# A change to a kernel

A Trainium2 kernel in raw Bass. Each change is traced through the code before it is run; then its result is given, and at the end why.

## The inputs

From the reference program:

~~~python
kernel_name = 'mk_adaln_d2_jaxref_r8_f7acf5'
~~~

The reference program's inputs, by name, type and shape:

~~~text
L0_attn_x: float32 [2, 1024, 256]
L0_attn_Wq: float32 [256, 256]
L0_attn_bq: float32 [256]
L0_attn_Wk: float32 [256, 256]
L0_attn_bk: float32 [256]
L0_attn_Wv: float32 [256, 256]
L0_attn_bv: float32 [256]
L0_ffn_gate_w: float32 [64, 256]
L0_ffn_gu_w: float32 [64, 128, 256]
L0_ffn_dp_w: float32 [64, 256, 64]
L0_ffn_sh_gate_w: float32 [64, 256]
L0_ffn_sh_up_w: float32 [64, 256]
L0_ffn_sh_down_w: float32 [256, 64]
L0_ffn_sh_gate1_w: float32 [1, 256]
L0_c: float32 [2, 256]
L0_wmod: float32 [256, 1536]
L1_attn_W_query: float32 [256, 256]
L1_attn_W_key: float32 [256, 256]
L1_attn_W_value: float32 [256, 256]
L1_attn_W_out: float32 [256, 256]
L1_attn_b_out: float32 [256]
L1_ffn_W_q: float32 [256, 128]
L1_ffn_keys: float32 [2, 64, 64]
L1_ffn_down_embed: float32 [512, 256]
L1_ffn_up_embed: float32 [512, 256]
L1_ffn_gate_w: float32 [256, 1024]
L1_ffn_up_w: float32 [256, 1024]
L1_ffn_down_w: float32 [1024, 256]
L1_c: float32 [2, 256]
L1_wmod: float32 [256, 1536]
~~~

## The kernel

This version passes the check below. Parts that the changes do not touch are left out, as marked.

~~~python
from contextlib import ExitStack
import concourse.bass as bass
from concourse import mybir
F32 = mybir.dt.float32
F32R = mybir.dt.float32r
BF16 = mybir.dt.bfloat16
U32 = mybir.dt.uint32
ALU = mybir.AluOpType
ACT = mybir.ActivationFunctionType
AX = mybir.AxisListType
P = 128
BATCH, SEQ, D = 2, 1024, 256
T = BATCH * SEQ
NT = T // P
TB = SEQ // P
KC = D // P
GW = 512
NG = T // GW
GB = SEQ // GW
# ... lines 20 to 22 left out
HEADS, HD = 16, 16
INTER = 1024
PAIRS1 = INTER // P
R1, NKEY, NEXP = 128, 64, 512
NA = NEXP // NKEY
SA, CA_, GA, SB_, CB, GB_ = range(6)
CXR = 32 + HD
MASKED = -1.0e30
REPLACED = -3.0e38
C_ID, C_MS, C_MT, C_BLK, C_IOTA, C_RANK, C_SEL, C_SELR = 0, 128, 256, 384, 392, 456, 464, 976
C_N = 1104
def bc(ap, axis, n):
    v = ap.unsqueeze(axis)
    shape = list(v.shape)
    shape[axis] = n
    return v.to_broadcast(shape)
class Tick:
    def __init__(self, sem):
        self.sem, self.n = sem, 0
# ... lines 42 to 47 left out
def build(nc, a):
    ctx = ExitStack()
    held = []
    def sem(name):
        held.append(nc.alloc_semaphore(name=name))
        return held[-1]
    def recycle(since):
        nc.clear_and_free_semaphores(held[since:])
        del held[since:]
        nc.all_engine_barrier()
    def sb(stack, name, shape, dt=F32):
        return stack.enter_context(nc.sbuf_tensor(name, shape, dt))
    with ctx:
        wt_dram = nc.dram_tensor("router_weights_t", (2 * PAIRS0, T), F32, kind="Internal").ap()
        qk_dram = nc.dram_tensor("qk_parts", (2, 3, BATCH * D, SEQ), BF16, kind="Internal").ap()
        ctx_dram = nc.dram_tensor("context_t", (BATCH * HEADS * CXR, SEQ), F32, kind="Internal").ap()
        rz_dram = nc.dram_tensor("inverse_sums", (BATCH * HEADS, SEQ), F32, kind="Internal").ap()
        ps = ctx.enter_context(nc.psum_tensor("ps", [P, 8, GW], F32))
        consts = sb(ctx, "consts", [P, C_N])
        cbf = sb(ctx, "cbf", [P, 384], BF16)
        x_tok = sb(ctx, "x_tok", [P, NT, D])
        h_t = sb(ctx, "h_t", [P, KC, T])
        h_hi = sb(ctx, "h_hi", [P, KC, T], F32R)
        h_lo = sb(ctx, "h_lo", [P, KC, T], F32R)
        xn = sb(ctx, "xn", [P, NT, D])
# ... lines 73 to 76 left out
        half = sb(ctx, "minus_half", [P, NT])
        cond = sb(ctx, "cond", [P, 2, KC, BATCH])
        csilu = sb(ctx, "csilu", [P, 2, KC, BATCH])
        modc = sb(ctx, "modc", [P, 2, 12, BATCH])
        gtmp = sb(ctx, "gtmp", [P, 2, 2, 2, KC, BATCH])
        ident = consts[:, C_ID:C_ID + P]
# ... lines 83 to 86 left out
        def mod_col(layer, which, c, b):
            return modc[:, layer, which * KC + c, b:b + 1]
        s_var, s_rstd, s_half = sem("ln_var"), sem("ln_rstd"), sem("ln_half")
        def ln_pool(pool, ln, groups=range(NG)):
            for g in groups:
                pool.wait_ge(s_var, ln * NG + g + 1)
                nc.gpsimd.tensor_tensor(rstd[:, 4 * g:4 * g + 4], veps[:, 4 * g:4 * g + 4], half[:, 4 * g:4 * g + 4],
                                        ALU.pow).then_inc(s_rstd, 1)
# ... lines 95 to 103 left out
        def ln_rows(dve, g, ready, ln):
            dve.wait_ge(s_rstd, ln * NG + g + 1)
            for t in range(4 * g, 4 * g + 4):
                last = nc.vector.tensor_scalar(xn[:, t, :], x_tok[:, t, :], mv[:, t, 0:1], rstd[:, t:t + 1],
                                               ALU.subtract, ALU.mult)
            last.then_inc(ready, 1)
        def ln_transposes(g, bank):
            for c in range(KC):
                for j in range(4):
                    last = nc.tensor.transpose(ps[:, bank + c, j * P:(j + 1) * P],
                                               xn[:, 4 * g + j, c * P:(c + 1) * P], ident)
            return last
        def ln_modulate(layer, shift, scale, g, bank):
            for c in range(KC):
                last = nc.scalar.activation(h_t[:, c, g * GW:(g + 1) * GW], ps[:, bank + c, :], ACT.Identity,
                                            bias=mod_col(layer, shift, c, g // GB),
                                            scale=mod_col(layer, scale, c, g // GB))
            return last
        def high_h(layer, shift, scale, g, bank):
            for c in range(KC):
                last = nc.scalar.activation(h_hi[:, c, g * GW:(g + 1) * GW], ps[:, bank + c, :], ACT.Identity,
                                            bias=mod_col(layer, shift, c, g // GB),
                                            scale=mod_col(layer, scale, c, g // GB))
            return last
# ... lines 128 to 131 left out
        def chain(name, engine):
            tick = Tick(sem(name))
            def link(ins):
                tick.inc(ins)
                engine.wait_ge(tick.sem, tick.n)
            return link
# ... lines 138 to 158 left out
        kept = len(held)
        with ExitStack() as st:
# ... lines 161 to 175 left out
            rz = sb(st, "rz", [P, NT])
# ... lines 177 to 181 left out
            s_csilu, s_crep, s_modp, s_modd, s_ln, s_lnt, s_h = [sem(n) for n in
                ("a_csilu", "a_crep", "a_modp", "a_modd", "a_ln", "a_lnt", "a_h")]
            s_proj, s_pev_a, s_pev_d, s_cb = [sem(n) for n in ("a_proj", "a_pev_act", "a_pev_dve", "a_cb")]
            with nc.Block() as block:
# ... lines 186 to 202 left out
                def _(act):
                    act.wait_ge(s_cond, 16)
                    nc.scalar.activation(csilu[:, :, :, :], cond[:, :, :, :], ACT.Silu).then_inc(s_csilu, 1)
                    act.wait_ge(s_modd, 1)
                    act.wait_ge(s_bias, 48)
                    for g in range(NG):
                        act.wait_ge(s_lnt, g + 1)
                        ln_modulate(0, SA, CA_, g, 0).then_inc(s_h, 1)
                        for m in range(KC):
                            act.wait_ge(s_proj, 6 * g + m + 1)
                            nc.scalar.activation(qt[:, m, g * GW:(g + 1) * GW], ps[:, 2 + m, :], ACT.Identity,
                                                 bias=bqk[:, 0, m:m + 1]).then_inc(s_pev_a, 1)
# ... lines 215 to 249 left out
                def _(pool):
                    nc.gpsimd.memset(half[:, :], -0.5).then_inc(s_half, 1)
                    pool.wait_ge(s_half, 1)
                    ln_pool(pool, 0)
# ... lines 254 to 297 left out
            with nc.Block() as block:
                @block.tensor
                def _(pe):
# ... lines 301 to 317 left out
                    for t in range(NT):
# ... lines 319 to 322 left out
                        for j in range(i + 1):
                            if j == 0 and t:
                                pe.wait_ge(s_ptd, t)
                            if j == 4:
                                last.then_inc(s_pt, 1)
                                done = len([u for u in hi_blocks if u < t])
# ... lines 329 to 386 left out
        with ExitStack() as st:
# ... lines 388 to 398 left out
            s_gw, s_ln, s_lnt, s_h, s_hhi, s_lg, s_lgc, s_lev, s_exd, s_w, s_wtp, s_wte, s_wst = [sem(n) for n in
# ... lines 400 to 402 left out
                def _(sp):
                    sp.dma_start(gw[:, :, :], a["gate0"].rearrange("(k p) e -> p k e", p=P)).then_inc(s_gw, 16)
                    sp.wait_ge(s_wte, NG)
                    sp.dma_start(wt_dram, wt[:, :]).then_inc(s_wst, 16)
                    sp.wait_ge(s_wst, 16)
                @block.scalar
                def _(act):
                    for g in range(NG):
                        act.wait_ge(s_lnt, g + 1)
                        ln_modulate(0, SB_, CB, g, 2 * (g % 2)).then_inc(s_h, 1)
                        high_h(0, SB_, CB, g, 2 * (g % 2)).then_inc(s_hhi, 1)
                        act.wait_ge(s_lg, g + 1)
                        nc.scalar.copy(lg[:, 4 * g:4 * g + 4, :],
                                       ps[:, 4 + g % 2, 0:4 * (E0 + 2)].rearrange("p (t e) -> p t e", t=4))\
                            .then_inc(s_lgc, 1)
                    for t in range(NT):
                        act.wait_ge(s_lev, 1)
                        last = nc.scalar.activation(ex[:, t, :], lg[:, t, 0:E0], ACT.Exp, bias=ntop[:, t:t + 1])
                    nc.scalar.activation(esg[:, :], lg[:, :, E0], ACT.Exp, scale=-1.0).then_inc(s_exd, 1)
# ... lines 422 to 452 left out
                def _(pool):
                    ln_pool(pool, 1, range(2))
                    for g in range(NG):
                        if g + 2 < NG:
                            ln_pool(pool, 1, (g + 2,))
                        low_h(pool, g, s_hhi)
# ... lines 459 to 484 left out
        def ffn(tag, layer, pairs, w_ap, weighted, side=None):
            with ExitStack() as st:
                S = lambda n: sem(f"{tag}_{n}")
# ... lines 488 to 498 left out
                out_t = sb(st, f"{tag}_out", [P, KC, SEQ])
                raw_in = [S(f"raw{i}") for i in range(3)]
                wb_in = [S(f"wb{i}") for i in range(3)]
                s_whi, s_wlo, s_gu, s_silu, s_t, s_int, s_ihi, s_ilo, s_dn, s_acc, s_tr, s_add = [S(n) for n in
# ... lines 503 to 514 left out
                with nc.Block() as block:
                    @block.sync
                    def _(sp):
                        def load(b, q, slot):
# ... lines 519 to 524 left out
                            if weighted:
# ... lines 526 to 530 left out
                                rows = wt_dram[bass.ds(rows_at, 2), b * SEQ:(b + 1) * SEQ]
# ... lines 532 to 660 left out
                    def _(dve):
# ... lines 662 to 665 left out
                        def step(b, u, s):
# ... lines 667 to 669 left out
                            nc.vector.tensor_tensor(prod[:, s % 3, :], sg[:, s % 3, :], ps[:, 2 * (s % 2) + 1, :],
                                                    ALU.mult).then_inc(s_t, 1)
                            if not isinstance(u, int) or u >= 1:
                                inter_lo(b, u + (-1), (s - 1) % 6)
                        def add_back(b):
                            for t in range(TB):
                                dve.wait_ge(s_tr, b * TB + t + 1)
                                nc.vector.tensor_tensor(x_tok[:, b * TB + t, :], ps[:, 4 + t % 4, 0:D],
                                                        x_tok[:, b * TB + t, :], ALU.add).then_inc(s_add, 1)
# ... lines 679 to 696 left out
                    def _(pool):
# ... lines 698 to 701 left out
                        def weigh(b, u, s, loads):
# ... lines 703 to 707 left out
                            nc.gpsimd.tensor_tensor(inter[:, s % 3, :], prod[:, s % 3, :],
                                                    wbc[:, s // 2, (s % 2) * GW:(s % 2 + 1) * GW],
                                                    ALU.mult).then_inc(s_int, 1)
# ... lines 711 to 715 left out
                        for b in range(BATCH):
# ... lines 717 to 724 left out
                                        if weighted:
                                            weigh(b, it * 6 + s, s % 6,
                                                  it * 16 + 16 * (b * n_slot[(s // 2) % 3] + s // 6 + 1))
                            for u in range(HEAD + 6 * loops, units):
# ... lines 729 to 734 stand in the diff
          with ExitStack() as st:
            wqkv = sb(st, "wqkv1", [P, 3, KC, D])
            wmod = sb(st, "wmod1", [P, KC, 6 * D])
            part1 = sb(st, "part1", [P, 4, GW], BF16)
# ... lines 739 to 741 left out
            s_wmod, s_w, s_modp, s_modd, s_ln, s_lnt, s_h, s_proj, s_p1, s_p3, s_v = [sem(n) for n in
                ("e_wmod", "e_w", "e_modp", "e_modd", "e_ln", "e_lnt", "e_h", "e_proj", "e_p1", "e_p3", "e_v")]
            s_sts = [sem(f"e_st{i}") for i in range(4)]
            s_gap = sem("e_gap")
            NJ = 4 * NG
            with nc.Block() as block:
                @block.sync
                def _(sp):
                    sp.dma_start(wmod[:, :, :], a["wmod1"].rearrange("(k p) n -> p k n", p=P)).then_inc(s_wmod, 16)
                    for n, w in enumerate(("wq1", "wk1", "wv1")):
                        sp.dma_start(wqkv[:, n], a[w].rearrange("(k p) n -> p k n", p=P)).then_inc(s_w, 16)
                    for j in range(NJ):
                        g, w, m = j // 4, (j // 2) % 2, j % 2
                        b, col = g // GB, (g % GB) * GW
                        sp.wait_ge(s_p3, j + 1)
                        for n, part in enumerate((part1, part2, part3)):
                            sp.dma_start(qk_dram[w, n, b * D + m * P:b * D + (m + 1) * P, col:col + GW],
                                         part[:, j % 4, :]).then_inc(s_sts[j % 4], 16)
                    for i in range(4):
                        sp.wait_ge(s_sts[i], 48 * (NJ // 4))
                @block.scalar
                def _(act):
                    act.wait_ge(s_modd, 1)
                    for g in range(NG):
                        act.wait_ge(s_lnt, g + 1)
                        ln_modulate(1, SA, CA_, g, 0).then_inc(s_h, 1)
                        for j in range(4 * g, 4 * g + 4):
                            act.wait_ge(s_proj, 6 * g + j % 4 + 1)
                            if j >= 4:
                                act.wait_ge(s_sts[j % 4], 48 * (j // 4))
                            nc.scalar.copy(part1[:, j % 4, :], ps[:, 2 + j % 4, :]).then_inc(s_p1, 1)
# ... lines 773 to 804 left out
                def _(pool):
                    ln_pool(pool, 2)
                    gap = vs[:, :, :, HD:32].rearrange("p u t d -> p (u t) d")
                    nc.gpsimd.memset(gap.bitcast(F32), 0.0).then_inc(s_gap, 1)
                    nc.gpsimd.memset(ones[:, :], 1.0).then_inc(s_gap, 1)
                    pool.wait_ge(s_gap, 2)
                    nc.gpsimd.tensor_copy(gap[:, :, 0], ones[:, :])
# ... lines 812 to 840 left out
          with ExitStack() as st:
            NU = BATCH * HEADS
            NS = 4
            KR = 6 * HD
            KM = KR + 3 * TB
            tiles = [(0, j) for j in range(4)] + [(1, j) for j in range(8)]
            NTI = len(tiles)
            RING = 6
# ... lines 849 to 851 left out
            LAG = 5
# ... lines 853 to 865 left out
            qk_in = [sem(f"f_qk{i}") for i in range(NS)]
            s_init, s_v, s_si, s_mx, s_mp, s_row, s_st, s_exp, s_av, s_cx, s_hia, s_hid, s_lop, s_lod, s_dch = [
                sem(f"f_{n}") for n in ("init", "v", "s", "mx", "mp", "row", "st", "exp", "av", "cx", "hi_act",
                                        "hi_dve", "lo_pool", "lo_dve", "dve")]
            s_cst = [sem("f_cst0"), sem("f_cst1")]
            s_seen = sem("f_seen")
# ... lines 872 to 884 left out
            with nc.Block() as block:
                @block.sync
                def _(sp):
                    def load(u, slot, used):
                        row = u * HD if isinstance(u, int) else sp.snap(u * HD)
                        if used is not None:
                            sp.wait_ge(s_st, used)
                        for r, n in ((0, 3), (3 * HD, 2), (5 * HD, 1)):
                            sp.dma_start(qs[r:r + n * HD, slot, :],
                                         qk_dram[0, 0:n, bass.ds(row, HD), :]).then_inc(qk_in[slot], 16)
                            sp.dma_start(ks[r:r + n * HD, slot, :],
                                         bc(qk_dram[1, 3 - n, bass.ds(row, HD), :], 0, n)).then_inc(qk_in[slot], 16)
                    def store(u, par, count):
                        row = u * CXR if isinstance(u, int) else sp.snap(u * CXR)
                        sp.wait_ge(s_cx, count)
                        sp.sem_inc(s_seen, 1)
                        sp.dma_start(ctx_dram[bass.ds(row, CXR), :], cx[:, par, :]).then_inc(s_cst[par], 16)
                    sp.wait_ge(s_init, 2)
                    for u in range(4):
                        load(u, u, None)
                    store(0, 0, 2)
                    with sp.Fori(0, (NU - 4) // 4) as it:
# ... lines 907 to 914 stand in the diff
                def _(pool):
                    nc.gpsimd.memset(ks[:, :, :], 1.0).then_inc(s_init, 1)
                    nc.gpsimd.memset(qs[:, :, :], 0.0).then_inc(s_init, 1)
                    nc.gpsimd.memset(mparts[:, :], 0.0).then_inc(s_init, 1)
                    def values(u, slot):
                        at = u if isinstance(u, int) else pool.snap(u)
                        if not isinstance(u, int):
                            pool.wait_ge(s_av, u * NTI - NTI)
                        nc.gpsimd.tensor_copy(vnow[:, slot, :, :],
                                              vs[:, bass.ds(at, 1), :, :].rearrange("p a t d -> p (a t) d"))\
# ... lines 925 to 942 left out
                def _(pe):
                    def s_item(w, u, sl, i):
                        half = (w * (TB + 1) + i) % 2
# ... lines 946 to 998 left out
                    def unit(u, s):
                        for n in range(NTI):
# ... lines 1001 to 1004 left out
                            at = before(u, n, LAG)
# ... lines 1006 to 1021 left out
                def _(act):
# ... lines 1023 to 1027 left out
                    def high(u, n):
# ... lines 1029 to 1035 left out
                    def unit(u, s):
                        for n in range(NTI):
                            w = width(n)
                            act.wait_ge(s_st, u * NTI + (n + 1))
                            at = before(u, n, RING)
                            if at:
                                act.wait_ge(*lo_count(*at))
                            nc.scalar.activation(ptile[:, n % RING, 0:w], ps[:, 4 + n % 2, 0:w], ACT.Exp,
                                                 scale=HD ** -0.5).then_inc(s_exp, 1)
                            at = before(u, n, 1)
# ... lines 1046 to 1059 left out
                def _(dve):
# ... lines 1061 to 1063 left out
                    def maxima(w, u, i):
                        half = (w * (TB + 1) + i) % 2
# ... lines 1066 to 1083 left out
                    def max_rows(w, u):
                        half = (w * (TB + 1) + TB) % 2
                        dve.wait_ge(s_si, u * (TB + 1) + (TB + 1))
                        rows = slice(KR, KM)
                        nc.vector.tensor_tensor(qs[rows, w % NS, :].rearrange("p (i q) -> p i q", i=TB),
                                                bc(ps[rows, 2 * half, 0:64].bitcast(BF16), 1, TB),
                                                bc(blk[rows, :], 2, P), ALU.mult).then_inc(s_row, 1)
                    def high(u, n):
# ... lines 1092 to 1098 left out
                    def low(u, n):
# ... lines 1100 to 1111 left out
                    def unit(u, s):
                        for n in range(NTI):
                            for v, i in ITEMS[n]:
                                if i < TB and (not isinstance(u, int) or u + v < NU):
                                    maxima((s + v) % 4, u + v, i)
                            if n == TB - EARLY and (not isinstance(u, int) or u + 1 < NU):
                                minus_max((s + 1) % 4, u + 1)
                            if n == 7 and (not isinstance(u, int) or u + 1 < NU):
                                max_rows((s + 1) % 4, u + 1)
                            at = before(u, n, 1)
                            if at:
                                high(*at)
                            at = before(u, n, 2)
                            if at:
                                low(*at)
                    unit(0, 0)
                    with dve.Fori(0, (NU - 4) // 4) as it:
                        for s in range(4):
# ... lines 1130 to 1313 stand in the diff
                ids = sb(mid, "ids", [P, NT, 2, TOPK], U32)
                idf = sb(mid, "idf", [P, NT, 2, TOPK])
                ctop = sb(mid, "ctop", [P, NT, TOPK])
                cntj = sb(mid, "cntj", [P, NT, TOPK])
# ... lines 1318 to 1323 left out
                eq = sb(mid, "eq", [P, NKEY, TOPK])
                iota = consts[:, C_IOTA:C_IOTA + NKEY]
                rank = consts[:, C_RANK:C_RANK + TOPK]
                s_cd, s_ce, s_zd, s_lz = [sem(f"i_{n}") for n in ("cd", "ce", "zd", "lz")]
                routing = Tick(sem("i_routing"))
# ... lines 1329 to 1336 left out
                def route_dve(dve, k):
                    def link(ins):
                        routing.inc(ins)
                        dve.wait_ge(routing.sem, routing.n)
# ... lines 1341 to 1382 left out
                    elif k < RANKS + NT:
# ... lines 1384 to 1388 left out
                        if t == NT - 1:
# ... lines 1390 to 1392 left out
                            nc.vector.tensor_reduce(zc[:, :], rowp[:, :, :], AX.X, ALU.add).then_inc(s_zd, 1)
                    elif k == RANKS + NT:
                        dve.wait_ge(s_zd, 1)
                        nc.vector.reciprocal(rzc[:, :], zc[:, :])
                        link(nc.vector.tensor_scalar(far[:, :, :], idf[:, :, 0, :], float(NA), None, ALU.is_ge))
                        link(nc.vector.tensor_tensor(far[:, :, :], far[:, :, :], rowp[:, :, :], ALU.mult))
                        link(nc.vector.tensor_reduce(far_s[:, :], far[:, :, :], AX.X, ALU.add))
                        nc.vector.tensor_tensor(us[:, :, NA + NKEY], far_s[:, :], rzc[:, :], ALU.mult)
                    elif k == RANKS + NT + 1:
                        nc.vector.tensor_tensor(us[:, :, NA:NA + NKEY], rt[:, :, 1, :], bc(srt[:, :, 1, 0], 2, NKEY),
                                                ALU.subtract)
                        link(nc.vector.tensor_tensor(us[:, :, 0:NA], rt[:, :, 0, 0:NA], bc(srt[:, :, 0, 0], 2, NA),
                                                     ALU.subtract))
                        dve.wait_ge(s_lz, 1)
                        nc.vector.tensor_tensor(us[:, :, 0:NA], us[:, :, 0:NA], bc(lnz[:, :], 2, NA),
                                                ALU.subtract).then_inc(s_u, 1)
                ffn("i", 1, PAIRS1, a["mlp"], False, (route_act, route_dve))
            with ExitStack() as st:
# ... lines 1411 to 1413 left out
                sel = sb(st, "sel_r", [P, SELW], F32R)
                de_hi, de_lo = [sb(st, n, [P, KC, NEXP], F32R) for n in ("de_hi", "de_lo")]
                ue_hi, ue_lo = [sb(st, n, [P, NEXP // P, D], F32R) for n in ("ue_hi", "ue_lo")]
                us_hi, us_lo = [sb(st, n, [NA + NKEY + 1, T], F32R) for n in ("us_t_hi", "us_t_lo")]
# ... lines 1418 to 1425 stand in the diff
                s_selr, s_whi, s_wlo, s_ut, s_uhi, s_ulo, s_ex, s_px, s_pe, s_far = [sem(f"j_{n}") for n in
                    ("selr", "whi", "wlo", "ut", "uhi", "ulo", "ex", "px", "pe", "far")]
                s_sc, s_silu, s_cf, s_chi, s_clo, s_up, s_oe, s_tr, s_add, s_store = [sem(f"j_{n}") for n in
                    ("sc", "silu", "cf", "chi", "clo", "up", "oe", "tr", "add", "store")]
                ROWS = NA + NKEY + 1
                with nc.Block() as block:
                    @block.sync
                    def _(sp):
                        for t in range(NT):
                            sp.wait_ge(s_add, t + 1)
                            sp.dma_start(a["out"][t // TB, (t % TB) * P:(t % TB + 1) * P, :], x_tok[:, t, :])\
                                .then_inc(s_store, 16)
                        sp.wait_ge(s_store, 16 * NT)
                    @block.scalar
                    def _(act):
                        for n in range(NT // 2):
                            act.wait_ge(s_ut, n + 1)
                            nc.scalar.copy(us_hi[:, n * 256:(n + 1) * 256].rearrange("p (s h) -> p h s", h=2),
# ... lines 1444 to 1450 left out
                        def high(u):
# ... lines 1452 to 1454 left out
                            nc.scalar.copy(c_hi[:, u % 3, :], coef[:, u % 3, :]).then_inc(s_chi, 1)
                        for u in range(units):
                            act.wait_ge(s_sc, u + 1)
                            if u >= 2:
                                act.wait_ge(s_cf, u - 1)
                            nc.scalar.activation(score[:, u % 2, :], ps[:, u % 2, :], ACT.Silu).then_inc(s_silu, 1)
                            if u:
                                high(u - 1)
                        high(units - 1)
                    @block.gpsimd
                    def _(pool):
                        pool.wait_ge(s_emb, 32)
                        nc.gpsimd.tensor_copy(de_hi[:, :, :], de[:, :, :]).then_inc(s_whi, 1)
                        nc.gpsimd.tensor_copy(ue_hi[:, :, :], ue[:, :, :]).then_inc(s_whi, 1)
                        pool.wait_ge(s_whi, 2)
                        nc.gpsimd.tensor_tensor(de_lo[:, :, :], de[:, :, :], de_hi[:, :, :].bitcast(F32),
                                                ALU.subtract).then_inc(s_wlo, 1)
                        nc.gpsimd.tensor_tensor(ue_lo[:, :, :], ue[:, :, :], ue_hi[:, :, :].bitcast(F32),
                                                ALU.subtract).then_inc(s_wlo, 1)
                    @block.vector
                    def _(dve):
                        link = chain("j_dve", dve)
                        nc.vector.tensor_copy(sel[:, :], consts[:, C_SEL:C_SEL + SELW]).then_inc(s_selr, 1)
                        for n in range(NT // 2):
# ... lines 1479 to 1481 left out
                            nc.vector.tensor_copy(view(ud_t[:, cols]),
                                                  ps[0:NA + NKEY, 2 * (n % 2) + 1, 0:256]
# ... lines 1484 to 1488 left out
                        for j in range(units):
                            g, e = divmod(j, NE)
# ... lines 1491 to 1500 left out
                        def low(u):
# ... lines 1502 to 1504 left out
                        def finish(g):
                            dve.wait_ge(s_up, NE * (g + 1))
                            for c in range(KC):
                                nc.vector.tensor_scalar(out_t[:, c, g * GW:(g + 1) * GW], ps[:, 2 + 2 * (g % 2) + c, :],
                                                        mod_col(1, GB_, c, g // GB), None, ALU.mult).then_inc(s_oe, 1)
                        def add(g):
                            for t in range(4 * g, 4 * g + 4):
                                dve.wait_ge(s_tr, t + 1)
                                nc.vector.tensor_tensor(x_tok[:, t, :], ps[:, 6 + t % 2, 0:D], x_tok[:, t, :],
                                                        ALU.add).then_inc(s_add, 1)
                        for u in range(units):
# ... lines 1516 to 1519 left out
                            nc.vector.tensor_tensor(coef[:, u % 3, :], score[:, u % 2, :],
                                                    pexp[:, e, g * GW:(g + 1) * GW], ALU.mult).then_inc(s_cf, 1)
# ... lines 1522 to 1656 left out
~~~

## The check

Each version is built for the chip and then run in the instruction-level simulator with its race detector on. The run must end, and the outputs must be finite and agree with the reference within bounds. A version can fail by a data race, a semaphore race, a deadlock, NaN or inf, wrong values, a read of memory that it has not written, or a refusal by the build. The simulator fills memory that was never written with NaN and refuses most reads of bytes that still belong to an earlier tile.

## Change 1, to the kernel above

~~~diff
--- before.py
+++ after.py
@@ -729,6 +729,29 @@
                                 straight(b, u)
         ffn("d", 0, PAIRS0, a["moe"], True)
         recycle(kept)
+        cxt0, cxl0 = h_t[:, :, SEQ:], h_t[:, :, 0:SEQ]
+        rzb0 = sb(ctx, "rzb0", [P, KC, SEQ])
+        z128 = sb(ctx, "z128", [P, BATCH, P])
+        rz128 = sb(ctx, "rz128", [P, BATCH, P])
+        wo = sb(ctx, "wo", [P, KC, D])
+        bo = sb(ctx, "bo", [P, KC])
+        s_wo, s_z0, s_rz0, s_rst0, s_c0, s_rzb0 = [sem(f"f_{n}") for n in ("wo", "z0", "rz0", "rst0", "ctx0", "rzb0")]
+        def load_sums(sp, b, ready):
+            rows = ctx_dram.rearrange("(u r) n -> u r n", r=CXR)[b * HEADS:(b + 1) * HEADS, HD, :]
+            sp.dma_start(z128[:, b, :], rows.rearrange("u (a n) -> u a n", a=P // HEADS)).then_inc(ready, 16)
+        def load_context(sp, b, high, low, ready):
+            rows = ctx_dram.rearrange("(u r) n -> u r n", r=CXR)
+            for k in range(KC):
+                u = b * HEADS + k * P // HD
+                for dst, r in ((high, 0), (low, 32)):
+                    sp.dma_start(dst[:, k, :], rows[u:u + P // HD, r:r + HD, :]).then_inc(ready, 16)
+        def store_inverse(sp, b, done):
+            sp.dma_start(rz_dram[b * HEADS:(b + 1) * HEADS, :].rearrange("u (a n) -> (u a) n", a=P // HEADS),
+                         rz128[:, b, :]).then_inc(done, 16)
+        def spread_inverse(sp, b, dst, ready):
+            for k in range(KC):
+                u = b * HEADS + k * P // HD
+                sp.dma_start(dst[:, k, :], bc(rz_dram[u:u + P // HD, :], 1, HD)).then_inc(ready, 16)
         with ExitStack() as vst_:
           vs = sb(vst_, "v_halves", [P, BATCH * HEADS, TB, CXR], F32R)
           ones = sb(vst_, "ones", [P, BATCH * HEADS * TB])
@@ -907,8 +930,19 @@
                         for s in range(4):
                             load(it * 4 + (4 + s), s, it * (4 * NTI) + NTI * (1 + s))
                             store(it * 4 + (1 + s), (1 + s) % 2, it * 8 + 2 * (2 + s))
+                    for i in range(2):
+                        sp.wait_ge(s_cst[i], 16 * (HEADS // 2))
+                    load_sums(sp, 0, s_z0)
+                    load_context(sp, 0, cxt0, cxl0, s_c0)
+                    sp.dma_start(wo[:, :, :], a["wo1"].rearrange("(k p) n -> p k n", p=P)).then_inc(s_wo, 16)
+                    sp.dma_start(bo[:, :], a["bo1"]).then_inc(s_wo, 16)
                     for u in range(NU - 3, NU):
                         store(u, u % 2, 2 * u + 2)
+                        if u == NU - 2:
+                            sp.wait_ge(s_rz0, 1)
+                            store_inverse(sp, 0, s_rst0)
+                            sp.wait_ge(s_rst0, 16)
+                            spread_inverse(sp, 0, rzb0, s_rzb0)
                     for i in range(2):
                         sp.wait_ge(s_cst[i], 16 * (NU // 2))
                 @block.gpsimd
@@ -1130,184 +1164,178 @@
                             unit(it * 4 + (1 + s), 1 + s)
                     for u in range(NU - 3, NU):
                         unit(u, u % 4)
+                        if u == NU - 3:
+                            dve.wait_ge(s_z0, 16)
+                            nc.vector.reciprocal(rz128[:, 0, :], z128[:, 0, :]).then_inc(s_rz0, 1)
                     high(NU - 1, NTI - 1)
                     low(NU - 1, NTI - 2)
                     low(NU - 1, NTI - 1)
-        with ExitStack() as st:
-            wo = sb(st, "wo", [P, KC, D])
-            bo = sb(st, "bo", [P, KC])
-            cxt = sb(st, "cxt", [P, BATCH, KC, SEQ])
-            cxl = sb(st, "cxl", [P, BATCH, KC, SEQ])
-            out_t = sb(st, "att_out_t", [P, KC, T])
-            z128 = sb(st, "z128", [P, BATCH * HEADS * SEQ // P])
-            rz128 = sb(st, "rz128", [P, BATCH * HEADS * SEQ // P])
-            rzb = sb(st, "rzb", [P, BATCH, KC, SEQ])
-            s_w, s_c, s_o, s_oe, s_tr, s_add, s_z, s_rz, s_rst, s_cn = [sem(f"g_{n}") for n in
-                ("w", "c", "o", "oe", "tr", "add", "z", "rz", "rst", "cn")]
-            s_rzb = [sem(f"g_rzb{i}") for i in range(4)]
-            s_cs = sem("g_cs")
-            with nc.Block() as block:
-                @block.sync
-                def _(sp):
-                    rows = ctx_dram.rearrange("(u r) n -> u r n", r=CXR)
-                    sp.dma_start(z128[:, :], rows[:, HD, :].rearrange("u (a n) -> u a n", a=P // (BATCH * HEADS)))\
-                        .then_inc(s_z, 16)
-                    sp.dma_start(wo[:, :, :], a["wo1"].rearrange("(k p) n -> p k n", p=P)).then_inc(s_w, 16)
-                    sp.dma_start(bo[:, :], a["bo1"]).then_inc(s_w, 16)
-                    for b in range(BATCH):
-                        for k in range(KC):
-                            u = b * HEADS + k * P // HD
-                            for dst, r in ((cxt, 0), (cxl, 32)):
-                                sp.dma_start(dst[:, b, k, :], rows[u:u + P // HD, r:r + HD, :]).then_inc(s_c, 16)
-                    sp.wait_ge(s_rz, 1)
-                    sp.dma_start(rz_dram.rearrange("u (a n) -> (u a) n", a=P // (BATCH * HEADS)),
-                                 rz128[:, :]).then_inc(s_rst, 16)
-                    sp.wait_ge(s_rst, 16)
-                    for i in range(4):
-                        b, k = divmod(i, KC)
-                        rows = rz_dram[b * HEADS + k * 8:b * HEADS + k * 8 + 8, :]
-                        sp.dma_start(rzb[:, b, k, :], bc(rows, 1, HD)).then_inc(s_rzb[i], 16)
-                @block.tensor
-                def _(pe):
-                    pe.wait_ge(s_w, 32)
-                    for g in range(NG):
-                        pe.wait_ge(s_cn, KC * (g // GB + 1))
-                        for m in range(KC):
-                            if g >= 2:
-                                pe.wait_ge(s_oe, 2 * (g - 2) + m + 1)
-                            for k in range(KC):
-                                last = nc.tensor.matmul(ps[:, 2 * (g % 2) + m, :], wo[:, k, m * P:(m + 1) * P],
-                                                        cxt[:, g // GB, k, (g % GB) * GW:(g % GB + 1) * GW],
-                                                        start=k == 0, stop=k == KC - 1)
-                            last.then_inc(s_o, 1)
-                        pe.wait_ge(s_oe, 2 * g + 2)
-                        for t in range(4 * g, 4 * g + 4):
-                            if t >= 4:
-                                pe.wait_ge(s_add, t - 3)
-                            for c in range(KC):
-                                last = nc.tensor.transpose(ps[:, 4 + t % 4, c * P:(c + 1) * P],
-                                                           out_t[:, c, t * P:(t + 1) * P], ident)
-                            last.then_inc(s_tr, 1)
-                @block.vector
-                def _(dve):
-                    dve.wait_ge(s_z, 16)
-                    nc.vector.reciprocal(rz128[:, :], z128[:, :]).then_inc(s_rz, 1)
-                    dve.wait_ge(s_c, 16 * 8)
-                    nc.vector.tensor_tensor(cxt[:, :, :, :].rearrange("p b k n -> p (b k n)"),
-                                            cxt[:, :, :, :].rearrange("p b k n -> p (b k n)"),
-                                            cxl[:, :, :, :].rearrange("p b k n -> p (b k n)"),
-                                            ALU.add).then_inc(s_cs, 1)
-                    dve.wait_ge(s_cs, 1)
-                    for i in range(4):
-                        b, k = divmod(i, KC)
-                        dve.wait_ge(s_rzb[i], 16)
-                        nc.vector.tensor_tensor(cxt[:, b, k, :], cxt[:, b, k, :], rzb[:, b, k, :],
-                                                ALU.mult).then_inc(s_cn, 1)
-                    dve.wait_ge(s_w, 32)
-                    for g in range(NG):
-                        for m in range(KC):
-                            dve.wait_ge(s_o, 2 * g + m + 1)
-                            nc.vector.tensor_scalar(out_t[:, m, g * GW:(g + 1) * GW], ps[:, 2 * (g % 2) + m, :],
-                                                    bo[:, m:m + 1], mod_col(1, GA, m, g // GB),
-                                                    ALU.add, ALU.mult).then_inc(s_oe, 1)
-                        for t in range(4 * g, 4 * g + 4):
-                            dve.wait_ge(s_tr, t + 1)
-                            nc.vector.tensor_tensor(x_tok[:, t, :], ps[:, 4 + t % 4, 0:D], x_tok[:, t, :],
-                                                    ALU.add).then_inc(s_add, 1)
-        recycle(kept)
         with ExitStack() as keep:
             de = sb(keep, "de_t", [P, KC, NEXP])
             ue = sb(keep, "ue", [P, NEXP // P, D])
             us = sb(keep, "us", [P, NT, NA + NKEY + 1])
             ud = sb(keep, "ud", [P, NT, NA + NKEY])
-            s_w, s_emb, s_u = sem("h_w"), sem("h_embed"), sem("h_u")
             with ExitStack() as mid:
                 rt = sb(mid, "rt", [P, NT, 2, NKEY])
                 with ExitStack() as st:
                     wq = sb(st, "wq_r", [P, KC, R1])
                     keys = sb(st, "keys", [P, 2, NKEY])
                     qr = sb(st, "qr", [P, T])
-                    s_ln, s_lnt, s_h, s_hhi, s_q, s_qe, s_r, s_re, s_re2 = [sem(f"h_{n}") for n in
-                        ("ln", "lnt", "h", "h_hi", "q", "qe", "r", "re_act", "re_dve")]
+                    out_t = sb(st, "att_out_t", [P, 2, KC, GW])
+                    cxt1 = sb(st, "cxt1", [P, KC, SEQ])
+                    cxl1 = sb(st, "cxl1", [P, KC, SEQ])
+                    rzb1 = sb(st, "rzb1", [P, KC, SEQ])
+                    bg = sb(st, "bias_gate", [P, KC, BATCH])
+                    cxt, cxl, rzb = (cxt0, cxt1), (cxl0, cxl1), (rzb0, rzb1)
+                    s_w, s_emb, s_z, s_rz, s_rst, s_c, s_bg, s_o, s_gate, s_tr, s_add, s_cs, s_cn, s_ln, s_lnt, \
+                        s_h, s_hhi, s_q, s_qe, s_r, s_rea, s_red = [sem(f"g_{n}") for n in
+                            ("w", "embed", "z", "rz", "rst", "ctx", "bias", "o", "gate", "tr", "add", "sum", "norm",
+                             "ln", "lnt", "h", "h_hi", "q", "qe", "r", "re_act", "re_dve")]
+                    s_rzb1 = sem("g_rzb")
                     with nc.Block() as block:
                         @block.sync
                         def _(sp):
+                            load_sums(sp, 1, s_z)
+                            load_context(sp, 1, cxt1, cxl1, s_c)
                             sp.dma_start(wq[:, :, :], a["wq_r"].rearrange("(k p) n -> p k n", p=P)).then_inc(s_w, 16)
                             for half in range(2):
                                 sp.dma_start(keys[half * 64:(half + 1) * 64, :, :],
                                              a["keys"].rearrange("t d k -> d t k")).then_inc(s_w, 16)
+                            sp.wait_ge(s_rz, 1)
+                            store_inverse(sp, 1, s_rst)
+                            sp.wait_ge(s_rst, 16)
+                            spread_inverse(sp, 1, rzb1, s_rzb1)
                             sp.dma_start(de[:, :, :], a["de_t"].rearrange("(k p) e -> p k e", p=P)).then_inc(s_emb, 16)
                             sp.dma_start(ue[:, :, :], a["ue"].rearrange("(e p) h -> p e h", p=P)).then_inc(s_emb, 16)
+                            sp.wait_ge(s_emb, 32)
                         @block.scalar
                         def _(act):
-                            def query(g):
-                                act.wait_ge(s_q, g + 1)
-                                nc.scalar.copy(qr[:, g * GW:(g + 1) * GW], ps[:, 4 + g % 2, :]).then_inc(s_qe, 1)
-                            for g in range(NG):
-                                act.wait_ge(s_lnt, g + 1)
-                                ln_modulate(1, SB_, CB, g, 2 * (g % 2)).then_inc(s_h, 1)
-                                high_h(1, SB_, CB, g, 2 * (g % 2)).then_inc(s_hhi, 1)
-                                if g:
-                                    query(g - 1)
-                            query(NG - 1)
-                            for n in range(TB // 2):
-                                act.wait_ge(s_r, 2 * n + 2)
-                                nc.scalar.copy(rt[:, 4 * n + 2:4 * n + 4, :, :],
-                                               ps[:, 2:4, 0:2 * NKEY].rearrange("p h (t k) -> p h t k", t=2))\
-                                    .then_inc(s_re, 1)
+                            act.wait_ge(s_bg, 1)
+                            for g in range(NG + 2):
+                                if g < NG:
+                                    act.wait_ge(s_o, g + 1)
+                                    if g >= 2:
+                                        act.wait_ge(s_tr, 2 * (g - 1))
+                                    for m in range(KC):
+                                        last = nc.scalar.activation(out_t[:, g % 2, m, :], ps[:, m, :], ACT.Identity,
+                                                                    bias=bg[:, m, g // GB:g // GB + 1],
+                                                                    scale=mod_col(1, GA, m, g // GB))
+                                    last.then_inc(s_gate, 1)
+                                if g >= 2:
+                                    act.wait_ge(s_q, g - 1)
+                                    nc.scalar.copy(qr[:, (g - 2) * GW:(g - 1) * GW], ps[:, 2 + g % 2, :]).then_inc(s_qe, 1)
+                                if 1 <= g <= NG:
+                                    act.wait_ge(s_lnt, g)
+                                    ln_modulate(1, SB_, CB, g - 1, 6).then_inc(s_h, 1)
+                                    high_h(1, SB_, CB, g - 1, 6).then_inc(s_hhi, 1)
+                            for n in range(1, TB, 2):
+                                act.wait_ge(s_r, n + 1)
+                                nc.scalar.copy(rt[:, 2 * n:2 * n + 2, :, :],
+                                               ps[:, 6:8, 0:2 * NKEY].rearrange("p h (t k) -> p h t k", t=2))\
+                                    .then_inc(s_rea, 1)
                         @block.vector
                         def _(dve):
-                            link = chain("h_dve", dve)
+                            link = chain("g_dve", dve)
+                            def normed(b, k):
+                                dve.wait_ge(s_cs, KC * b + k + 1)
+                                dve.wait_ge(s_rzb[b], 16 * (k + 1))
+                                nc.vector.tensor_tensor(cxt[b][:, k, :], cxt[b][:, k, :], rzb[b][:, k, :],
+                                                        ALU.mult).then_inc(s_cn, 1)
+                            s_rzb = (s_rzb0, s_rzb1)
+                            dve.wait_ge(s_wo, 32)
+                            nc.vector.tensor_tensor(bg[:, :, :], modc[:, 1, GA * KC:(GA + 1) * KC, :],
+                                                    bc(bo[:, :], 2, BATCH), ALU.mult).then_inc(s_bg, 1)
+                            dve.wait_ge(s_z, 16)
+                            nc.vector.reciprocal(rz128[:, 1, :], z128[:, 1, :]).then_inc(s_rz, 1)
+                            for k in range(KC):
+                                normed(0, k)
                             for g in range(NG):
+                                for i in range(2):
+                                    dve.wait_ge(s_tr, 2 * g + i + 1)
+                                    t = 4 * g + 2 * i
+                                    last = nc.vector.tensor_tensor(x_tok[:, t:t + 2, :],
+                                                                   ps[:, 4 + i, :].rearrange("p (t d) -> p t d", t=2),
+                                                                   x_tok[:, t:t + 2, :], ALU.add)
+                                    last.then_inc(s_add, 1)
+                                dve.wait_ge(s_add, 2 * g + 2)
                                 ln_stats(g, link)
-                                if g:
-                                    ln_rows(dve, g - 1, s_ln, 3)
-                            ln_rows(dve, NG - 1, s_ln, 3)
-                            for n in range(TB // 2):
-                                dve.wait_ge(s_r, 2 * n + 1)
-                                nc.vector.tensor_copy(rt[:, 4 * n:4 * n + 2, :, :],
-                                                      ps[:, 6:8, 0:2 * NKEY].rearrange("p h (t k) -> p h t k", t=2))\
-                                    .then_inc(s_re2, 1)
+                                if g == 0:
+                                    for k in range(KC):
+                                        normed(1, k)
+                                ln_rows(dve, g, s_ln, 3)
+                            for n in range(0, TB, 2):
+                                dve.wait_ge(s_r, n + 1)
+                                nc.vector.tensor_copy(rt[:, 2 * n:2 * n + 2, :, :],
+                                                      ps[:, 2:4, 0:2 * NKEY].rearrange("p h (t k) -> p h t k", t=2))\
+                                    .then_inc(s_red, 1)
                         @block.gpsimd
                         def _(pool):
-                            ln_pool(pool, 3, range(2))
+                            for b in range(BATCH):
+                                pool.wait_ge((s_c0, s_c)[b], 16 * 2 * KC)
+                                for k in range(KC):
+                                    nc.gpsimd.tensor_tensor(cxt[b][:, k, :], cxt[b][:, k, :], cxl[b][:, k, :],
+                                                            ALU.add).then_inc(s_cs, 1)
                             for g in range(NG):
-                                if g + 2 < NG:
-                                    ln_pool(pool, 3, (g + 2,))
+                                ln_pool(pool, 3, (g,))
                                 low_h(pool, g, s_hhi)
                         @block.tensor
                         def _(pe):
-                            def query(g):
-                                pe.wait_ge(s_h, g + 1)
+                            pe.wait_ge(s_wo, 32)
+                            for g in range(NG + 2):
+                                if g < NG:
+                                    if g % GB == 0:
+                                        pe.wait_ge(s_cn, KC * (g // GB + 1))
+                                    if g:
+                                        pe.wait_ge(s_gate, g)
+                                    for m in range(KC):
+                                        for k in range(KC):
+                                            last = nc.tensor.matmul(ps[:, m, :], wo[:, k, m * P:(m + 1) * P],
+                                                                    cxt[g // GB][:, k, (g % GB) * GW:(g % GB + 1) * GW],
+                                                                    start=k == 0, stop=k == KC - 1)
+                                    last.then_inc(s_o, 1)
                                 if g >= 2:
-                                    pe.wait_ge(s_qe, g - 1)
-                                for k in range(KC):
-                                    last = nc.tensor.matmul(ps[:, 4 + g % 2, :], wq[:, k, :],
-                                                            h_t[:, k, g * GW:(g + 1) * GW],
-                                                            start=k == 0, stop=k == KC - 1)
-                                last.then_inc(s_q, 1)
-                            pe.wait_ge(s_w, 48)
-                            for g in range(NG):
-                                pe.wait_ge(s_ln, g + 1)
-                                if g >= 2:
-                                    pe.wait_ge(s_hhi, g - 1)
-                                ln_transposes(g, 2 * (g % 2)).then_inc(s_lnt, 1)
-                                if g:
-                                    query(g - 1)
-                            query(NG - 1)
+                                    if g == 2:
+                                        pe.wait_ge(s_w, 48)
+                                    pe.wait_ge(s_h, g - 1)
+                                    if g >= 4:
+                                        pe.wait_ge(s_qe, g - 3)
+                                    for k in range(KC):
+                                        last = nc.tensor.matmul(ps[:, 2 + g % 2, :], wq[:, k, :],
+                                                                h_t[:, k, (g - 2) * GW:(g - 1) * GW],
+                                                                start=k == 0, stop=k == KC - 1)
+                                    last.then_inc(s_q, 1)
+                                if 1 <= g <= NG:
+                                    pe.wait_ge(s_ln, g)
+                                    if g >= 2:
+                                        pe.wait_ge(s_hhi, g - 1)
+                                    ln_transposes(g - 1, 6).then_inc(s_lnt, 1)
+                                if g < NG:
+                                    pe.wait_ge(s_gate, g + 1)
+                                    for i in range(2):
+                                        if g:
+                                            pe.wait_ge(s_add, 2 * (g - 1) + i + 1)
+                                        for t in range(2):
+                                            for c in range(KC):
+                                                at = (2 * i + t) * P
+                                                last = nc.tensor.transpose(
+                                                    ps[:, 4 + i, t * D + c * P:t * D + (c + 1) * P],
+                                                    out_t[:, g % 2, c, at:at + P], ident)
+                                        last.then_inc(s_tr, 1)
                             pe.wait_ge(s_qe, NG)
                             pe.wait_ge(s_hhi, NG)
                             for n in range(TB):
                                 if n >= 2:
-                                    pe.wait_ge(s_re if n % 2 else s_re2, n // 2)
+                                    pe.wait_ge(s_rea if n % 2 else s_red, n // 2)
                                 for half in range(2):
                                     for w in range(2):
                                         r = slice(half * 64, half * 64 + 64)
                                         last = nc.tensor.matmul(
-                                            ps[:, (2 if n % 2 else 6) + half, w * NKEY:(w + 1) * NKEY],
+                                            ps[:, (6 if n % 2 else 2) + half, w * NKEY:(w + 1) * NKEY],
                                             qr[r, w * SEQ + n * P:w * SEQ + (n + 1) * P], keys[r, w, :],
                                             start=True, stop=True)
                                 last.then_inc(s_r, 1)
+                recycle(kept)
+                s_u = sem("i_us")
                 room = xn[:, :, :].rearrange("p t d -> p (t d)").rearrange("p (a t i j) -> p a t i j", a=4, t=NT, i=TOPK)
                 cand, csel, cprob, eqa = [room[:, n] for n in range(4)]
                 srt = sb(mid, "srt", [P, NT, 2, TOPK])
@@ -1418,8 +1446,8 @@
                 ud_t = sb(st, "ud_t", [NA + NKEY, T], F32R)
                 pexp = sb(st, "pexp", [P, NEXP // P, T])
                 pex = sb(st, "pex", [P, 2, GW])
-                score = sb(st, "score", [P, 2, GW])
-                coef = sb(st, "coef", [P, 3, GW])
+                room = xn[:, :, :].rearrange("p (r a) d -> p r (a d)", a=2)
+                score, coef = room[:, 0:2, :], room[:, 2:5, :]
                 c_hi = sb(st, "coef_hi", [P, 3, GW], F32R)
                 c_lo = sb(st, "coef_lo", [P, 3, GW], F32R)
                 out_t = h_t
~~~

### Trace

1. Hunks in order.
 - Before the V stack: new tensors in `ctx` (`rzb0` 8 KiB, `z128`, `rz128`, `wo`, `bo`), aliases `cxt0`/`cxl0` of the two halves of `h_t`, six semaphores, and four DMA helpers.
 - Attention SP stream: waits on `s_cst` at 128, batch 0 loads, and a store and spread of the inverse sums between the last stores.
 - Attention DVE stream: a reciprocal after unit 29.
 - The separate output-projection block and its `recycle(kept)` go. Projection, LN, query and router scores become one block on banks 0-1, 2-3, 4-5 and 6-7. `recycle(kept)` and `s_u = sem("i_us")` follow it.
 - Last block: `score` and `coef` become views of `xn`.

2. Helper shapes. `load_sums` takes 16 rows of 1024 and splits each with a = 8 into [16, 8, 128] for `z128[:, b, :]`, which is [128, 128]. `store_inverse` uses the same (u a) order. `spread_inverse` for k=1, b=1 has u = 16+8 = 24, rows 24..31, broadcast to [8, 16, 1024] for a [128, 1024] destination. `load_context` gives [8, 16, 1024] per (k, part). Each source has the element count of its destination, and partition 16·head+d agrees between context and inverse.

3. Are the batch 0 rows in DRAM before they are read? After `Fori(0, 7)` the stores issued are u = 0..28: 15 on parity 0 and 14 on parity 1. `sp.wait_ge(s_cst[i], 16 * (HEADS // 2))` asks for 128, eight stores each, which covers u = 0..15. With two stores of one parity in flight, 128 could be a mixture. The writer of `cx` that would separate them is in left-out lines; a two-slot buffer needs such a wait, but it is not printed. No finding rests on this.

4. Does the DVE reciprocal close a cycle? DVE stops after unit 29 on `s_z0`. SP reaches `load_sums` after `store(28)`, which needs `s_cx` 58, the result of unit 28. `s_cx` incrementers are left out; with LAG 5 of 12 items unit 28 finishes inside unit 29. SP then waits `s_rz0` only after `store(30)`, while DVE has already moved on to units 30 and 31. No cycle is visible.

5. `h_t` aliasing. `cxl0` is columns 0..1023 and `cxt0` is 1024..2047. ACT first writes columns 0..511 in `ln_modulate(1, ..., 0, 6)` after `s_lnt` 1. That follows `s_ln` 1, then `s_tr`, `s_gate`, `s_o` 1 and `s_cn` 2, each of which follows `s_cs` from Pool's read of `cxl0`. Columns 1024 and up are written for group 2 after `s_lnt` 3, which PE issues after the group 1 matmuls that read `cxt0`. The skill's tensor-engine page says matmuls complete in program order, so both reuses are ordered.

6. PSUM in the merged block. Banks 0-1: PE at g waits `s_gate` g, ACT having read them. Banks 4-5: PE waits `s_add` 2(g-1)+i+1. Banks 6-7: PE waits `s_hhi` g-1. Query bank 2+g%2: at g=4 bank 2 waits `s_qe` 1, the copy of g=2; at g=5 bank 3 waits 2. Router tail: n=0 takes banks 2-3 after `s_qe` 4, n=1 takes 6-7 after `s_hhi` 4; n=2 waits `s_red` 1, n=3 waits `s_rea` 1, n=7 waits `s_rea` 3. Slot `2 * n` gives 0, 4, 8, 12 on DVE and 2, 6, 10, 14 on ACT, which covers `rt`. The banks are clean.

7. Cycles in the merged block. At g=0 PE needs `s_cn` 2, then `s_gate` 1 from ACT, then posts `s_tr` 2. At g=1 it needs `s_ln` 1, from DVE after Pool's `ln_pool`; Pool first finishes both context sums, which need only `s_c0` and `s_c` at 64 (four DMAs each). At g=2 it needs `s_cn` 4, given by `normed(1, k)` before `ln_rows(0)`. At g=5 it needs `s_h` 4 and `s_qe` 2. ACT at g=2 needs `s_q` 1, posted before PE waits `s_ln` 2. It progresses.

8. Arithmetic: `bg` = gate·bias, and ACT gives gate·ps + gate·bias, equal to the old add then multiply.

9. Inverse spread. `spread_inverse` issues, back to back on SP, two DMAs (k=0, k=1), both with `.then_inc(ready, 16)` on the same semaphore. The reader is `dve.wait_ge(s_rzb[b], 16 * (k + 1))` then a multiply by `rzb[b][:, k, :]`. Can 16 be met without the first DMA having landed? SP places no wait between the two. Each covers 128 partitions and runs on 16 engines that finish independently. The skill's DMA page states that with two DMAs in flight on one semaphore, the wait for the first can pass on early completions of the second, and asks for one semaphore per in-flight slot. Value 16 can be, say, 10 from k=0 and 6 from k=1. The removed code had `s_rzb = [sem(f"g_rzb{i}") for i in range(4)]`, one per DMA.

10. Does anything else order it? For b=1 the transfers run inside the same block, and SP issues only embedding loads after them. DVE's `s_cs` wait concerns Pool's sum, not `rzb1`. For b=0 the attention SP stream ends on `s_cst` only, with no wait on `s_rzb0`, so its wait at 16 has two unordered incrementers as well. The k=1 wait at 32 is full and sound. The k=0 wait is a semaphore race, and for b=1 the read of `rzb[b][:, 0, :]` is unordered under it.

11. Recycling. `s_emb` is now made after `kept`, so `recycle(kept)` clears and frees it. The last block still has `pool.wait_ge(s_emb, 32)`, untouched by the diff, and no DMA increments it again. That wait stands at zero for ever, or rides on whichever later semaphore took the number. `sp.wait_ge(s_emb, 32)` in the merged block secures the data but not this wait. It is a second fault, met two blocks later.

12. Last hunk: `xn` as [P, 8, 512] gives slots 0-1 for `score` and 2-4 for `coef`, disjoint, and `finish` writes `h_t`. Any other use of `xn` there is not printed. `score` and `coef` are written before they are read.

13. Weighing. Two faults remain. The stale `s_emb` wait comes late, and its form (hang or a borrowed count) depends on number reuse. The shared `s_rzb0`/`s_rzb1` with a wait at 16 is met earlier, and is a wait that different increments can satisfy on any schedule with both DMAs in flight. The forecast is a semaphore race report at the `normed` wait, with a hang at `s_emb` as the runner-up.

Verdict before the run: it fails with a semaphore race (chance of passing: 9 in 100).

### Result

The version failed with a semaphore race.

~~~text
SemaphoreRace: DVE (I-5919) waits for semaphore $108 f_rzb0 >= 16, which can be met by SP (I-3575) (incremented it to 16) and also by SP (I-3576) (incremented it to 32): on hardware the wait may pass after either.
~~~

## Trying a fix

Step 9 found it: $108 `f_rzb0` >= 16 in DVE's `normed` can be met by SP I-3575 or I-3576, the two spread DMAs. Each needs its own semaphore; `s_rzb1` repeats the slip. Step 11's `s_emb` needs allocation ahead of `kept` to survive `recycle(kept)`.

~~~diff
--- before.py
+++ after.py
@@ -157,4 +157,5 @@
                 last = nc.vector.tensor_scalar(part, part, 1.0, None, ALU.add)
             return last
+        s_emb = sem("h_embed")
         kept = len(held)
         with ExitStack() as st:
@@ -736,5 +737,6 @@
         wo = sb(ctx, "wo", [P, KC, D])
         bo = sb(ctx, "bo", [P, KC])
-        s_wo, s_z0, s_rz0, s_rst0, s_c0, s_rzb0 = [sem(f"f_{n}") for n in ("wo", "z0", "rz0", "rst0", "ctx0", "rzb0")]
+        s_wo, s_z0, s_rz0, s_rst0, s_c0 = [sem(f"f_{n}") for n in ("wo", "z0", "rz0", "rst0", "ctx0")]
+        s_rzb0 = [sem(f"f_rzb0_{k}") for k in range(KC)]
         def load_sums(sp, b, ready):
             rows = ctx_dram.rearrange("(u r) n -> u r n", r=CXR)[b * HEADS:(b + 1) * HEADS, HD, :]
@@ -752,5 +754,5 @@
             for k in range(KC):
                 u = b * HEADS + k * P // HD
-                sp.dma_start(dst[:, k, :], bc(rz_dram[u:u + P // HD, :], 1, HD)).then_inc(ready, 16)
+                sp.dma_start(dst[:, k, :], bc(rz_dram[u:u + P // HD, :], 1, HD)).then_inc(ready[k], 16)
         with ExitStack() as vst_:
           vs = sb(vst_, "v_halves", [P, BATCH * HEADS, TB, CXR], F32R)
@@ -1188,9 +1190,9 @@
                     bg = sb(st, "bias_gate", [P, KC, BATCH])
                     cxt, cxl, rzb = (cxt0, cxt1), (cxl0, cxl1), (rzb0, rzb1)
-                    s_w, s_emb, s_z, s_rz, s_rst, s_c, s_bg, s_o, s_gate, s_tr, s_add, s_cs, s_cn, s_ln, s_lnt, \
+                    s_w, s_z, s_rz, s_rst, s_c, s_bg, s_o, s_gate, s_tr, s_add, s_cs, s_cn, s_ln, s_lnt, \
                         s_h, s_hhi, s_q, s_qe, s_r, s_rea, s_red = [sem(f"g_{n}") for n in
-                            ("w", "embed", "z", "rz", "rst", "ctx", "bias", "o", "gate", "tr", "add", "sum", "norm",
+                            ("w", "z", "rz", "rst", "ctx", "bias", "o", "gate", "tr", "add", "sum", "norm",
                              "ln", "lnt", "h", "h_hi", "q", "qe", "r", "re_act", "re_dve")]
-                    s_rzb1 = sem("g_rzb")
+                    s_rzb1 = [sem(f"g_rzb{k}") for k in range(KC)]
                     with nc.Block() as block:
                         @block.sync
@@ -1239,5 +1241,5 @@
                             def normed(b, k):
                                 dve.wait_ge(s_cs, KC * b + k + 1)
-                                dve.wait_ge(s_rzb[b], 16 * (k + 1))
+                                dve.wait_ge(s_rzb[b][k], 16)
                                 nc.vector.tensor_tensor(cxt[b][:, k, :], cxt[b][:, k, :], rzb[b][:, k, :],
                                                         ALU.mult).then_inc(s_cn, 1)
~~~

Each spread DMA now raises its own semaphore once to 16, and `normed` waits on exactly that one, so no second increment can meet a wait. `s_emb` keeps its 32 through the recycle, so Pool's last-block wait is met. Three more semaphores are live at most, with no SBUF added. The risk left lies in later lines not printed and in the parity waits at 128, which likely rest on the unprinted writer of `cx`. A pass is likelier than not. Chance of passing: 77 in 100.

The patched version passed the check.

The pass confirms that one semaphore per spread DMA, each waited for at 16, removes the race; no chip run was made. The patch cures the fault and adds no order beyond what each multiply needs. Separate semaphores are one cure, not the only one: a wait for 32 before both multiplies would also remove the race. No run tested the `s_emb` hunk alone. It costs a semaphore number held throughout; deleting the last block's wait would also serve. At most two more semaphores are live at any point, not "Three more". The forecast's remark on `cx` guessed at left-out lines.

## Why change 1 failed

The Trainium skill's DMA page decides it: a DMA's increments come from engines that finish independently, so with two DMAs in flight on one semaphore only the full sum identifies either. The removed block gave each spread DMA its own `g_rzb{i}`. On a chip the multiply for k=0 of batch 1 could read bytes of `rzb` that the spread DMA has not yet written.

The trace in hindsight. The forecast of a semaphore race at the `normed` wait was right, and steps 9 and 10 decided it. One detail of step 9 does not hold by the Trainium skill's DMA page: the source's outermost dimension is 8, in `bc(rz_dram[u:u + P // HD, :], 1, HD)`, so each DMA runs on at most 8 engines, not 16, and the sequencer posts at least 8 of its increments at once. Two such DMAs can reach 16 once both are issued, before any data has landed, so the finding stands and the example of 10 and 6 does not fit.

Step 11's stale `s_emb` wait was never reached as a failure, because the race was reported first. The patched version allocates `s_emb` ahead of `kept`, so the effect of the stale wait alone stays untested. Steps 3 and 4 rested on left-out lines about `cx` and `s_cx`, and step 12 on unprinted uses of `xn`; the pass of the patched version speaks for them in the simulator only.

To carry over. When a change merges per-DMA semaphores into one, check every wait below the full sum of the DMAs that can be in flight on it; 16 of 32 does not identify the first DMA.
